# Output-projection phase: deferred second-half sums, a second PSUM tile for the FFN products, batched stores, earlier wT loads, and double-buffered wo blocks

A Trainium2 kernel in Tile, reviewed for correctness before it was run.

## The reference

~~~python
import numpy as np
import jax
import jax.numpy as jnp
def _softmax(x, axis=-1):
    return jax.nn.softmax(x, axis=axis)
def _gelu(x):
    return jax.nn.gelu(x, approximate=True)
def _silu(x):
    return jax.nn.silu(x)
def _sigmoid(x):
    return jax.nn.sigmoid(x)
def _layernorm(x, axis=-1, eps=1e-05):
    m = jnp.mean(x, axis=axis, keepdims=True)
    v = jnp.var(x, axis=axis, keepdims=True)
    return (x - m) / jnp.sqrt(v + eps)
def _scatter_add(tgt, idx, src, axis=0):
    return tgt.at[idx].add(src)
def _segment_sum(src, seg, n):
    return jax.ops.segment_sum(src, seg, n)
kernel_name = 'mk_recurrent_d1_jaxref_r4_9e49bf'
def setup_inputs(seed: int=0):
    np.random.seed(seed)
    _w = jnp.asarray
    def _L0_attn_setup():
        import jax, jax.numpy as jnp
        import numpy as np
        B, N, H = (2, 1024, 512)
        NH, HD = (16, 128)
        BLK = 64
        EPS = 1e-06
        def _lightning_attn(x, slope_rate, w_qkv, w_gate, w_out, norm_w):
            b, n, _ = x.shape
            h, d = (NH, HD)
            nb = n // BLK
            qkv = jax.nn.silu(jnp.einsum('bnf,of->bno', x, w_qkv))
            qkv = qkv.reshape(b, n, h, 3 * d)
            q, k, v = jnp.split(qkv, 3, axis=-1)
            q = q.transpose(0, 2, 1, 3)
            k = k.transpose(0, 2, 1, 3)
            v = v.transpose(0, 2, 1, 3)
            s = slope_rate.astype(jnp.float32)
            arr = jnp.arange(1, BLK + 1, dtype=jnp.float32)
            q_decay = jnp.exp(-s * arr[:, None])
            k_decay = jnp.exp(-s * (BLK - arr)[:, None])
            idx = arr[:, None] - arr[None, :]
            diag_decay = jnp.where(idx >= 0, jnp.exp(-s * idx), 0.0)
            block_decay = jnp.exp(-s * BLK)
            qb = q.reshape(b, h, nb, BLK, d).transpose(2, 0, 1, 3, 4)
            kb = k.reshape(b, h, nb, BLK, d).transpose(2, 0, 1, 3, 4)
            vb = v.reshape(b, h, nb, BLK, d).transpose(2, 0, 1, 3, 4)
            def step(kv, blk):
                qi, ki, vi = blk
                o_inter = jnp.einsum('bhmd,bhde->bhme', qi * q_decay, kv)
                qk = jnp.einsum('bhmd,bhnd->bhmn', qi, ki) * diag_decay
                o_intra = jnp.einsum('bhmn,bhne->bhme', qk, vi)
                kv_new = block_decay * kv + jnp.einsum('bhmd,bhme->bhde', ki * k_decay, vi)
                return (kv_new, o_inter + o_intra)
            kv0 = jnp.zeros((b, h, d, d), dtype=jnp.float32)
            _, out = jax.lax.scan(step, kv0, (qb, kb, vb))
            out = out.transpose(1, 2, 0, 3, 4).reshape(b, h, n, d)
            out = out.transpose(0, 2, 1, 3).reshape(b, n, h * d)
            var = jnp.mean(out * out, axis=-1, keepdims=True)
            out = norm_w * (out * jax.lax.rsqrt(var + EPS))
            gate = jax.nn.sigmoid(jnp.einsum('bnf,of->bno', x, w_gate))
            return jnp.einsum('bno,fo->bnf', gate * out, w_out)
        key = jax.random.key(seed)
        ks = jax.random.split(key, 5)
        scale = 0.02
        x = jax.random.normal(ks[0], (B, N, H), dtype=jnp.float32)
        slopes = (1.0 / 2.0 ** (8.0 * np.arange(1, NH + 1) / NH)).astype(np.float32)
        slope_rate = jnp.asarray(slopes).reshape(NH, 1, 1)
        w_qkv = jax.random.normal(ks[1], (3 * NH * HD, H), dtype=jnp.float32) * scale
        w_gate = jax.random.normal(ks[2], (NH * HD, H), dtype=jnp.float32) * scale
        w_out = jax.random.normal(ks[3], (H, NH * HD), dtype=jnp.float32) * scale
        norm_w = jnp.ones((NH * HD,), dtype=jnp.float32)
        return {'hidden_states': x, 'slope_rate': slope_rate, 'w_qkv': w_qkv, 'w_gate': w_gate, 'w_out': w_out, 'norm_w': norm_w}
    _L0_attn_in = _L0_attn_setup()
    def _L0_ffn_setup():
        import jax, jax.numpy as jnp
        import numpy as np
        TOP_K = 8
        key = jax.random.key(seed)
        k1, k2, k3 = jax.random.split(key, 3)
        B, S, H, E = (4, 1024, 512, 64)
        hidden_states = jax.random.normal(k1, (B, S, H), dtype=jnp.float32)
        router_weight = jax.random.normal(k2, (E, H), dtype=jnp.float32)
        router_bias = jnp.zeros((E,), dtype=jnp.float32)
        expert_bias = jax.random.normal(k3, (E, H), dtype=jnp.float32) * 0.1
        return {'hidden_states': hidden_states, 'router_weight': router_weight, 'router_bias': router_bias, 'expert_bias': expert_bias}
    _L0_ffn_in = _L0_ffn_setup()
    _d = {'L0_attn_hidden_states': _L0_attn_in['hidden_states'], 'L0_attn_slope_rate': _L0_attn_in['slope_rate'], 'L0_attn_w_qkv': _L0_attn_in['w_qkv'], 'L0_attn_w_gate': _L0_attn_in['w_gate'], 'L0_attn_w_out': _L0_attn_in['w_out'], 'L0_attn_norm_w': _L0_attn_in['norm_w'], 'L0_ffn_router_weight': _L0_ffn_in['router_weight'], 'L0_ffn_router_bias': _L0_ffn_in['router_bias'], 'L0_ffn_expert_bias': _L0_ffn_in['expert_bias']}
    _x0 = _d['L0_attn_hidden_states']
    _d['L0_attn_hidden_states'] = jax.random.normal(jax.random.fold_in(jax.random.key(seed), 1), (4, 512, 512), dtype=_x0.dtype)
    del _x0
    return _d
def reference(L0_attn_hidden_states, L0_attn_slope_rate, L0_attn_w_qkv, L0_attn_w_gate, L0_attn_w_out, L0_attn_norm_w, L0_ffn_router_weight, L0_ffn_router_bias, L0_ffn_expert_bias):
    def _L0_attn_ref(hidden_states, slope_rate, w_qkv, w_gate, w_out, norm_w):
        import jax, jax.numpy as jnp
        import numpy as np
        B, N, H = (2, 1024, 512)
        NH, HD = (16, 128)
        BLK = 64
        EPS = 1e-06
        def _lightning_attn(x, slope_rate, w_qkv, w_gate, w_out, norm_w):
            b, n, _ = x.shape
            h, d = (NH, HD)
            nb = n // BLK
            qkv = jax.nn.silu(jnp.einsum('bnf,of->bno', x, w_qkv))
            qkv = qkv.reshape(b, n, h, 3 * d)
            q, k, v = jnp.split(qkv, 3, axis=-1)
            q = q.transpose(0, 2, 1, 3)
            k = k.transpose(0, 2, 1, 3)
            v = v.transpose(0, 2, 1, 3)
            s = slope_rate.astype(jnp.float32)
            arr = jnp.arange(1, BLK + 1, dtype=jnp.float32)
            q_decay = jnp.exp(-s * arr[:, None])
            k_decay = jnp.exp(-s * (BLK - arr)[:, None])
            idx = arr[:, None] - arr[None, :]
            diag_decay = jnp.where(idx >= 0, jnp.exp(-s * idx), 0.0)
            block_decay = jnp.exp(-s * BLK)
            qb = q.reshape(b, h, nb, BLK, d).transpose(2, 0, 1, 3, 4)
            kb = k.reshape(b, h, nb, BLK, d).transpose(2, 0, 1, 3, 4)
            vb = v.reshape(b, h, nb, BLK, d).transpose(2, 0, 1, 3, 4)
            def step(kv, blk):
                qi, ki, vi = blk
                o_inter = jnp.einsum('bhmd,bhde->bhme', qi * q_decay, kv)
                qk = jnp.einsum('bhmd,bhnd->bhmn', qi, ki) * diag_decay
                o_intra = jnp.einsum('bhmn,bhne->bhme', qk, vi)
                kv_new = block_decay * kv + jnp.einsum('bhmd,bhme->bhde', ki * k_decay, vi)
                return (kv_new, o_inter + o_intra)
            kv0 = jnp.zeros((b, h, d, d), dtype=jnp.float32)
            _, out = jax.lax.scan(step, kv0, (qb, kb, vb))
            out = out.transpose(1, 2, 0, 3, 4).reshape(b, h, n, d)
            out = out.transpose(0, 2, 1, 3).reshape(b, n, h * d)
            var = jnp.mean(out * out, axis=-1, keepdims=True)
            out = norm_w * (out * jax.lax.rsqrt(var + EPS))
            gate = jax.nn.sigmoid(jnp.einsum('bnf,of->bno', x, w_gate))
            return jnp.einsum('bno,fo->bnf', gate * out, w_out)
        return _lightning_attn(hidden_states, slope_rate, w_qkv, w_gate, w_out, norm_w)
    def _L0_ffn_ref(hidden_states, router_weight, router_bias, expert_bias):
        import jax, jax.numpy as jnp
        import numpy as np
        TOP_K = 8
        B, S, H = hidden_states.shape
        flat = hidden_states.reshape(B * S, H)
        logits = jnp.einsum('th,eh->te', flat, router_weight) + router_bias
        scores = jax.nn.softmax(logits, axis=-1)
        topk_w, topk_idx = jax.lax.top_k(scores, TOP_K)
        gathered_bias = expert_bias[topk_idx]
        out = flat * jnp.sum(topk_w, axis=-1, keepdims=True) + jnp.einsum('tk,tkh->th', topk_w, gathered_bias)
        return out.reshape(B, S, H)
    x = L0_attn_hidden_states
    xn = _layernorm(x, axis=-1)
    s = _L0_attn_ref(xn, L0_attn_slope_rate, L0_attn_w_qkv, L0_attn_w_gate, L0_attn_w_out, L0_attn_norm_w)
    g = _silu(_L0_ffn_ref(xn, L0_ffn_router_weight, L0_ffn_router_bias, L0_ffn_expert_bias))
    x = x + s * g
    return x
_drawn_inputs = setup_inputs
def setup_inputs(seed=0):
    import zlib
    import numpy as np
    out = dict(_drawn_inputs(seed))
    spreads = {'L0_attn_norm_w': (1.0, 0.2), 'L0_ffn_router_bias': (0.0, 0.1)}
    factors = {}
    for name, (base, spread) in spreads.items():
        noise = np.random.default_rng([zlib.crc32(name.encode()), seed]).standard_normal(out[name].shape)
        drawn = base * np.exp(spread * noise) if base else spread * noise
        out[name] = jnp.asarray(drawn.astype(out[name].dtype))
    for name, factor in factors.items():
        out[name] = (out[name] * factor).astype(out[name].dtype)
    return out
~~~

## The kernel before

This version passed the check below.

Parts that the change does not touch are left out, as marked.

~~~python
from contextlib import ExitStack
import concourse.bass as bass
import concourse.tile as tile
from concourse import mybir
from concourse._compat import with_exitstack
from concourse.masks import make_identity
F32 = mybir.dt.float32
F32R = mybir.dt.float32r
AF = mybir.ActivationFunctionType
ALU = mybir.AluOpType
AX = mybir.AxisListType
P = 128
NH = 16
GH = 2
NG = NH // GH
PB = 2
TOP_K = 8
LN_EPS = 1e-05
RMS_EPS = 1e-06
WARM = 32
PASSES = ((0, 0), (0, 1), (1, 0))
PRODUCTS = (
# ... lines 23 to 44 left out
):
    nc = tc.nc
    T, F = x.shape
    FC = F // P
    E = expert_b.shape[0]
    N = 512
    B = T // N
    NT = N // P
    KC = FC // 2
    VH = NH // 4
    VW = VH * P
    PSUM = bass.MemoryType.PSUM
    DRAM = bass.MemoryType.DRAM
    def pool(stack, name, bufs=1, **kw):
        return stack.enter_context(tc.tile_pool(name=name, bufs=bufs, **kw))
# ... lines 60 to 67 left out
    ps_mm = pool(ctx, "ps_mm", 4, space=PSUM)
    ps_sc = pool(ctx, "ps_sc", 3, space=PSUM)
    ps_o = pool(ctx, "ps_o", 1, space=PSUM)
    def tok(b, t):
        return bass.ds(b * N + t * P, P)
# ... lines 73 to 76 left out
    slopes = const.tile([P, NH], F32, tag="slopes", name="slopes")
    rb = const.tile([P, E], F32, tag="rb", name="rb")
    rw = const.tile([P, FC, E], F32, tag="rw", name="rw")
    nw = const.tile([P, NH], F32, tag="nw", name="nw")
    ident = const.tile([P, P], F32, tag="ident", name="ident")
    ones = const.tile([P, 1], F32, tag="ones", name="ones")
    mhalf = const.tile([P, NT], F32, tag="mhalf", name="mhalf")
    W = 2 * P
    decay_row = const.tile([NH, W], F32, tag="decay_row", name="decay_row")
    by_row = const.tile([P, 2], F32, tag="rest_of", name="rest_of")
    rest_of, slope_of = by_row[:, 0:1], by_row[0:NH, 1:2]
    kdecay = const.tile([P, NH], F32, tag="kdecay", name="kdecay")
    bdecay = const.tile([P, NH], F32, tag="bdecay", name="bdecay")
    rows_d = dram.tile([NH, W], F32, tag="decay_rows", name="decay_rows_d")
    decay_d = [dram.tile([P, W], F32, tag=f"decay{h}", name=f"decay_{h}") for h in range(NH)]
    v_d = {
        (b, g): dram.tile([NT, P, VW], F32, tag=f"v{b}_{g}", name=f"v_{b}_{g}")
        for b in range(B) for g in range(NH // VH)
    }
    xf_d = [dram.tile([P, PB, FC, P], F32, tag=f"xf{t}", name=f"xfd_{t}") for t in range(NT)]
    scores_d = [dram.tile([P, NT, E], F32, tag=f"sc{b}", name=f"scd_{b}") for b in range(B)]
    wT_d = [dram.tile([P, NT, P], F32, tag=f"wT{b}", name=f"wTd_{b}") for b in range(B)]
    blocks_d = {
        n: dram.tile([P, NT, 2, KC, P], F32, tag=f"b{n}", name=f"bd_{n}") for _, n, _, _ in PRODUCTS
    }
    NM, NQ, H2 = len(PRODUCTS), NG // 2, F // 2
    y_d = {
        (p, m, q): dram.tile([P, 2, N], F32, tag=f"y{p}_{m}_{q}", name=f"y_{p}_{m}_{q}")
        for p in range(B // PB) for m in range(NM) for q in range(NQ)
    }
    wo_d = [dram.tile([P, NM, NQ, H2], F32, tag=f"wo{j}", name=f"wo_{j}") for j in range(2)]
# ... lines 108 to 111 left out
    def warm_up(n):
        ps = ps_o.tile([P, P], F32, tag="o", name="warm")
# ... lines 114 to 134 left out
    stats = [const.tile([P, NT, 2], F32, tag=f"stats{b}", name=f"stats{b}") for b in range(B)]
    rstd_of = [const.tile([P, NT, PB], F32, tag=f"rstd{p}", name=f"rstd{p}") for p in range(B // PB)]
    rstd = [rstd_of[b // PB][:, :, b % PB] for b in range(B)]
    rms = [const.tile([P, NT], F32, tag=f"rms{b}", name=f"rms{b}") for b in range(B)]
    sumw = [const.tile([P, NT], F32, tag=f"sumw{b}", name=f"sumw{b}") for b in range(B)]
    xb_stack = ExitStack()
    XN = [n for _, n, _, _ in PRODUCTS]
    NX = 4
# ... lines 143 to 145 left out
    def block(p, i, xpool, slot):
        n = XN[i]
        blocks[p, n] = xpool.tile([P, NT, 2, KC, P], F32R, tag=f"x{slot}", name=f"blk_{n}_{p}")
    def load_block(p, i):
        nc.sync.dma_start(out=blocks[p, XN[i]].bitcast(F32), in_=blocks_d[XN[i]])
    scores, wT, sq = {}, {}, {}
    def normalise(dst, src, b, t):
        nc.vector.tensor_scalar(
            dst, src, stats[b][:, t, 0:1], rstd[b][:, t : t + 1], ALU.subtract, ALU.mult
        )
    def rsqrt(dst, var, scale, eps, name):
        n = dst.shape[1]
        v = small.tile([P, NT], F32, tag="var", name=f"v_{name}")
        nc.vector.tensor_scalar(v[:, 0:n], var, scale, eps, ALU.mult, ALU.add)
        nc.gpsimd.tensor_tensor(dst, v[:, 0:n], mhalf[:, 0:n], ALU.pow)
    xts = {}
    def load_x(stage, b, t, bufs=None):
        xt = stage.tile([P, F], F32, tag="x", name=f"x_{b}_{t}", bufs=bufs)
        nc.sync.dma_start(out=xt, in_=x[tok(b, t), :])
        xts[b, t] = xt
    def layer_norms(p, t, apart=False):
        var = small.tile([P, PB], F32, tag="lnvar", name=f"lnv_{p}_{t}")
        for j in range(PB):
            b = p * PB + j
            st = small.tile([P, nc.vector.BN_STATS_DIM], F32, tag="bn", name=f"bn_{b}_{t}")
            nc.vector.bn_stats(st, xts[b, t])
            nc.vector.bn_aggr(stats[b][:, t, :], st)
            nc.vector.tensor_scalar(
                var[:, j : j + 1], stats[b][:, t, 1:2], 1.0, LN_EPS, ALU.mult, ALU.add
            )
            if apart:
# ... lines 177 to 185 left out
    def transpose(stage, p, j, t, copy=True):
        b = p * PB + j
        if j == 0:
            xfs[p, t] = stage.tile([P, PB, FC, P], F32, tag="xf", name=f"xf_{p}_{t}", bufs=2)
        pt = ps_sc.tile([P, FC, P], F32, tag="sc", name=f"pt_{b}_{t}")
        for c in range(FC):
            nc.tensor.transpose(pt[:, c, :], xts[b, t][:, bass.ts(c, P)], ident)
        if copy:
            nc.scalar.copy(xfs[p, t][:, j], pt)
# ... lines 195 to 212 left out
    def combine(stage, p, t, eng, again=""):
        src = {}
        def sums():
            s = stage.tile([P, 4, KC, P], F32, tag="ts", name=f"ts_{p}_{t}{again}", bufs=1)
# ... lines 217 to 220 left out
        def split(which):
            split_blocks(p, t, eng, [(n, src[n]) for n in XN if n[0] == which])
        return sums, lambda: split("B"), lambda: split("T")
    def plain(p, t, eng):
        b11, b12, b21, b22 = halves(xfs[p, t])
        split_blocks(p, t, eng, (("B11", b11), ("T1", b12), ("B21", b21), ("B22", b22)))
    def load_xf(stage, t):
        p = 0
        xfs[p, t] = stage.tile([P, PB, FC, P], F32, tag="xf", name=f"xf_again_{p}_{t}", bufs=2)
# ... lines 230 to 234 left out
    def logits(stage, p, t, js=range(PB)):
        if t == 0 and 0 in js:
            scores[p] = stage.tile([P, PB, NT, E], F32, tag="scores", name=f"scores_{p}", bufs=2)
        if 0 in js:
            lg[p, t] = ps_sc.tile([P, PB, E], F32, tag="sc", name=f"lg_{p}_{t}")
# ... lines 240 to 247 left out
        nc.vector.tensor_tensor(
            scores[p][:, :, t, :], ps, rb[:, None, :].to_broadcast([P, PB, E]), ALU.add
        )
    def scores_less(p, what):
        sc = scores[p].rearrange("p b t e -> p (b t) e")
        if what == "top":
            scores[p, "top"] = small.tile([P, PB * NT], F32, tag="top", name=f"top_{p}", bufs=2)
            nc.vector.reduce_max(scores[p, "top"], sc, axis=AX.X)
        else:
            top = scores[p, "top"][:, :, None].to_broadcast([P, PB * NT, E])
            nc.vector.tensor_tensor(sc, sc, top, ALU.subtract)
    def scores_exp():
        for p in range(B // PB):
# ... lines 261 to 263 left out
    def routing(stage):
        sc, best, rest, den, both = ({} for _ in range(5))
        full = lambda a: a[:, :, None].to_broadcast([P, NT, E])
        def load():
            for b in range(B):
                sc[b] = stage.tile([P, NT, E], F32, tag="scores", name=f"scores_in_{b}", bufs=B)
                nc.sync.dma_start(out=sc[b], in_=scores_d[b])
        def total(b):
            den[b] = small.tile([P, NT], F32, tag="den", name=f"den_{b}")
            nc.vector.reduce_sum(den[b], sc[b], axis=AX.X)
            nc.vector.reciprocal(den[b], den[b])
        def norm(b):
            nc.vector.tensor_tensor(sc[b], sc[b], full(den[b]), ALU.mult)
        def best_of(b, t):
            if t == 0:
                best[b] = small.tile([P, NT, TOP_K], F32, tag="best", name=f"best_{b}")
                rest[b] = stage.tile([P, NT, E], F32, tag="rest", name=f"rest_{b}", bufs=1)
            nc.vector.max(best[b][:, t, :], sc[b][:, t, :])
            nc.vector.match_replace(rest[b][:, t, :], best[b][:, t, :], sc[b][:, t, :], 0.0)
        def keep(b):
            nc.vector.reduce_sum(sumw[b], best[b], axis=AX.X)
            nc.vector.tensor_tensor(sc[b], sc[b], rest[b], ALU.subtract)
        def high(b):
            both[b] = stage.tile([P, NT, 2, E], F32, tag="both", name=f"wboth_{b}", bufs=1)
            den[b] = small.tile([P, NT, E], F32R, tag="whi", name=f"whi_{b}", bufs=1)
            nc.vector.tensor_copy(den[b], sc[b])
        def high_copy(b):
            nc.vector.tensor_copy(both[b][:, :, 0, :], den[b].bitcast(F32))
        def low(b):
            nc.vector.tensor_tensor(both[b][:, :, 1, :], sc[b], den[b].bitcast(F32), ALU.subtract)
        def turn(b):
            pw = ps_sc.tile([P, NT, P], F32, tag="sc", name=f"pw_{b}")
            for t in range(NT):
                nc.tensor.transpose(pw[:, t, :], both[b][:, t].rearrange("p a e -> p (a e)"), ident)
            w = stage.tile([P, NT, P], F32R, tag="wT", name=f"wT_{b}", bufs=1)
# ... lines 299 to 307 left out
    class Weights:
# ... lines 309 to 312 left out
        def load(self):
            w = self.width
            self.raw = self.rawp.tile([P, 2, 2, w], F32, tag="raw", name=f"raw_{self.name}")
            todo = self.loads(self.raw)
            def some(n=len(todo)):
                for dst, src in [todo.pop(0) for _ in range(n)]:
                    nc.sync.dma_start(out=dst, in_=src)
            return some
        def sum_of(self, i, eng):
            r = self.raw
            if self.pieces:
                self.sum[i] = self.sump.tile([P, self.width], F32, tag=f"sum{i}", name=f"sum{i}_{self.name}")
            elif i == 0:
                self.whole = self.sump.tile([P, 4, self.width], F32, tag="sum", name=f"sum_{self.name}")
                self.sum = [self.whole[:, j] for j in range(4)]
            s = self.sum
            a, b, op = (
                (r[:, 1, 0], r[:, 1, 1], ALU.add),
                (s[0], r[:, 0, 0], ALU.subtract),
                (r[:, 0, 0], r[:, 1, 0], ALU.subtract),
                (r[:, 0, 1], s[1], ALU.subtract),
            )[i]
            m = 2 if self.pieces and eng is nc.gpsimd else 1
            for j in range(m):
                c = bass.ts(j, self.width // m)
                eng.tensor_tensor(s[i][:, c], a[:, c], b[:, c], op)
        def place(self, n):
            self.of[n] = self.wp.tile([P, 2, self.width], F32R, tag="w", name=f"w_{n}_{self.name}")
        def split_one(self, n, eng, piece=None, hi=False):
# ... lines 342 to 344 left out
            for i in (0, 1) if piece is None else (piece,):
                c = bass.ts(i, self.width // 2)
                if hi:
                    split_hi(self.of[n][:, 0, c], src[:, c])
# ... lines 349 to 351 left out
        def splits(self, lo_engines):
            w, r, s, wp = self.width, self.raw, self.whole, self.wp
            n = self.name
            wa = wp.tile([P, 2, 2, w], F32R, tag="wa", name=f"wa_{n}")
            wb = wp.tile([P, 2, w], F32R, tag="wb", name=f"wb_{n}")
            ws = wp.tile([P, 2, 4, w], F32R, tag="ws", name=f"ws_{n}")
# ... lines 358 to 371 left out
    def unit(name, operands, c11, rest, after):
        banks = [None] * 3
        s = {}
        def temp(tag):
            s[tag] = wk.tile([P, N], F32, tag=tag, name=f"{tag}_{name}", bufs=2 if tag == "a" else 1)
            return s[tag]
        def add(dst, bank, what):
            nc.vector.tensor_tensor(dst, bank, what, ALU.add)
        for i, (wn, xn, k, first) in enumerate(PRODUCTS):
            if i < 3:
                banks[k] = ps_mm.tile([P, N], F32, tag="mm", name=f"u{k}_{name}")
            ps = banks[k]
            for c in range(KC):
                for n, (wi, xi) in enumerate(PASSES):
                    lhsT, rhs = operands(wn, xn, wi, xi, c)
                    nc.tensor.matmul(
                        ps, lhsT, rhs, start=(first and c == 0 and n == 0),
                        stop=(c == KC - 1 and n == len(PASSES) - 1),
                        skip_group_check=not first,
                    )
            if i == 0:
                nc.scalar.copy(temp("s1"), ps)
            elif i == 1:
                add(temp("a"), ps, s["s1"])
            elif i == 2:
                add(temp("e"), ps, s["a"])
            elif i == 3:
                c11(ps)
            else:
                dst, then = rest[i - 4]()
                add(dst, ps, s["e" if i == 4 else "a"])
                then(dst)
            for f in after[i]:
                f()
    def plain_unit(name, operands, sink, after):
        for i in range(2):
            ps = [ps_mm.tile([P, N], F32, tag="mm", name=f"d{i}{j}_{name}") for j in range(2)]
            for k in range(2):
                for j in range(2):
                    xn = (("B11", "T1"), ("B21", "B22"))[k][j]
                    for c in range(KC):
                        for n, (wi, xi) in enumerate(PASSES):
                            lhsT, rhs = operands(f"A{i + 1}{k + 1}", xn, wi, xi, c)
                            nc.tensor.matmul(
                                ps[j], lhsT, rhs, start=(k == 0 and c == 0 and n == 0),
                                stop=(k == 1 and c == KC - 1 and n == len(PASSES) - 1),
                            )
                    if k == 1:
# ... lines 420 to 423 left out
    def nothing():
        return [[] for _ in PRODUCTS]
    def silu_of(dst, src, then=None):
        nc.scalar.activation(dst, src, AF.Silu)
        if then is not None:
            then()
    def v_weights(p, g, rawp, sump, wp):
        def loads(raw):
            r = raw.rearrange("p i k (c w) -> p i k c w", c=KC)
            per = VH // GH
            return [
                (r[:, i, k, :, bass.ts(j, GH * P)], w_v[(2 * g + i) * per + j][:, bass.ts(k, KC)])
                for i in range(2) for k in range(2) for j in range(per)
            ]
        return Weights(f"v_{p}_{g}", KC * VW, rawp, sump, wp, loads, True)
    def v_unit(p, g, t, w, outp, after, direct=False):
        name = f"v_{p}_{g}_{t}"
        def operands(wn, xn, wi, xi, c):
            return blocks[p, xn][:, t, xi, c], w.of[wn][:, wi, bass.ts(c, VW)]
        def sink(i, j):
            dst = outp.tile([P, VW], F32, tag="vout", name=f"vo{i}{j}_{name}")
            def store():
                nc.sync.dma_start(out=v_d[p * PB + j, 2 * g + i][t], in_=dst)
            return dst, lambda src: silu_of(dst, src, store)
        if direct:
            plain_unit(name, operands, lambda i, j, ps: sink(i, j)[1](ps), after)
# ... lines 450 to 462 left out
    def head_operands(p, w):
        def operands(wn, xn, wi, xi, c):
            return w.of[wn][:, wi, bass.ts(c, P)], blocks[p, xn][:, :, xi, c]
        return operands
    def qk_unit(p, h, w, attp, after):
        b0 = p * PB
        def sink(to, tag, j):
            def make():
                dst = attp.tile([P, N], F32, tag=tag, name=f"{tag}_{b0 + j}_{h}", bufs=3)
                to[b0 + j, h] = dst
                return dst, lambda src: silu_of(dst, src)
            return make
        unit(
# ... lines 476 to 478 left out
    def gate_unit(p, g, w, attp, after):
        b0, h = p * PB, g * GH
        def sink(j, i):
            def make():
                if (b0, h) not in gts:
                    for i2 in range(GH):
                        for j2 in range(PB):
                            s = (b0 + j2, h + i2)
                            gts[s] = attp.tile([P, N], F32, tag="gate", name="gt_%d_%d" % s, bufs=6)
                dst = gts[b0 + j, h + i]
                return dst, lambda src: nc.scalar.activation(dst, src, AF.Sigmoid)
            return make
        unit(
# ... lines 492 to 494 left out
    def load_v(p, h, attp):
        for j in reversed(range(PB)):
            b = p * PB + j
            vin[b, h] = attp.tile([P, NT, P], F32, tag="vin", name=f"vin_{b}_{h}", bufs=5)
            src = v_d[b, h // VH].rearrange("t p w -> p t w")
            nc.sync.dma_start(out=vin[b, h], in_=src[:, :, bass.ts(h % VH, P)])
    def load_decay(p, h, attp):
        dec[p, h] = attp.tile([P, 2, P], F32, tag="dec", name=f"dec_{p}_{h}", bufs=3)
# ... lines 503 to 509 left out
    def scores_qk(b, h, attp, psum=(ps_sc, "sc")):
        s, d = (b, h), dec[b // PB, h]
        q, k = chunks(qs[s]), chunks(ks[s])
        pa = ps_sc.tile([P, NT, P], F32, tag="sc", name=f"sa_{b}_{h}")
        for c in range(NT):
            nc.tensor.matmul(pa[:, c], k[:, c], q[:, c], start=True, stop=True)
        pk = psum[0].tile([P, NT - 1, P], F32, tag=psum[1], name=f"kt_{b}_{h}")
        for c in range(NT - 1):
            nc.tensor.transpose(pk[:, c], k[:, c], ident)
        at[s] = attp.tile([P, NT, P], F32, tag="at", name=f"at_{b}_{h}")
# ... lines 520 to 522 left out
        kd[s] = attp.tile([P, NT - 1, P], F32, tag="kd", name=f"kd_{b}_{h}")
        nc.scalar.activation(kd[s], pk, AF.Copy, scale=kdecay[:, h : h + 1])
        qd[s] = attp.tile([P, NT - 1, P], F32, tag="qd", name=f"qd_{b}_{h}")
# ... lines 526 to 530 left out
    def states(b, h, attp):
        s = (b, h)
        ps = ps_sc.tile([P, NT - 1, P], F32, tag="sc", name=f"ss_{b}_{h}")
        for c in range(NT - 1):
            nc.tensor.matmul(ps[:, c], kd[s][:, c], v_of(b, h, c), start=True, stop=True)
        r = attp.tile([P, NT - 1, P], F32, tag="st", name=f"st_{b}_{h}")
        nc.scalar.copy(r[:, 0], ps[:, 0])
        for c in range(1, NT - 1):
            nc.vector.scalar_tensor_tensor(
                r[:, c], r[:, c - 1], bdecay[:, h : h + 1], ps[:, c], ALU.mult, ALU.add
            )
        st[s] = r
    AN, BN = ([n[i] for n in PRODUCTS] for i in range(2))
    yb, ysums = {}, []
    def keep_y(b, h, y, attp):
# ... lines 546 to 550 left out
        def sum_of(n, a, b, op):
            yb[n] = attp.tile([P, N], F32, tag="ysum", name=f"y{n}_{p}_{g}", bufs=3)
            nc.vector.tensor_tensor(yb[n], yb[a], yb[b], op)
            store(n)
        if n in AN:
            store(n)
        for last, *what in (
            ("A11", "S3", "A11", "A21", ALU.subtract), ("A12", "S1", "A21", "A22", ALU.add),
            ("A12", "S2", "S1", "A11", ALU.subtract), ("A12", "S4", "A12", "S2", ALU.subtract),
        ):
            if n == last:
                ysums.append(lambda what=what: sum_of(*what))
    wosums = {}
    def load_wo_blocks(g, stage):
        w = wosums[g] = stage.tile([P, NM + 1, H2], F32, tag="wo", name=f"wosum_{g}", bufs=1)
        for i, n in enumerate(BN + ["B12"]):
            if n[0] == "B":
                k, j = int(n[1]) - 1, int(n[2]) - 1
                nc.sync.dma_start(out=w[:, i], in_=w_o[g][:, k, bass.ts(j, H2)])
    def sum_wo(g):
        w = wosums[g]
        of = {n: w[:, i] for i, n in enumerate(BN + ["B12"])}
        def sum_of(n, a, b):
            nc.vector.tensor_tensor(of[n], of[a], of[b], ALU.subtract)
            if n == "T4":
                nc.sync.dma_start(out=wo_d[g // NQ][:, :, g % NQ], in_=w[:, 0:NM])
        sums = ("T1", "B12", "B11"), ("T2", "B22", "T1"), ("T3", "B22", "B12"), ("T4", "B21", "T2")
        return [lambda a=a: sum_of(*a) for a in sums]
    def attend(b, h, attp, psum=(ps_o, "o")):
        s = (b, h)
        po = psum[0].tile([P, N], F32, tag=psum[1], name=f"o_{b}_{h}")
# ... lines 582 to 586 left out
        y = attp.tile([P, N], F32, tag="y", name=f"y_{b}_{h}", bufs=4)
        nc.vector.scalar_tensor_tensor(y, po, nw[:, h : h + 1], gts[s], ALU.mult, ALU.mult)
        keep_y(b, h, y, attp)
        if h == 0:
            sq[b] = wk.tile([P, N], F32, tag="sqs", name=f"sqs_{b}")
            nc.scalar.activation(sq[b], po, AF.Square)
        else:
            s1 = attp.tile([P, N], F32, tag="sqt", name=f"sq_{b}_{h}", bufs=1)
            nc.scalar.activation(s1, po, AF.Square)
            nc.gpsimd.tensor_tensor(sq[b], sq[b], s1, ALU.add)
    def attention(p, h, attp):
        b0, b1 = p * PB, p * PB + 1
        now = nothing()
        now[1] = [
            lambda: scores_qk(b1, h, attp), lambda: scores_qk(b0, h, attp, (ps_o, "o")),
        ]
        now[3] = [lambda: states(b1, h, attp), lambda: states(b0, h, attp)]
        now[6] = [lambda: attend(b1, h, attp), lambda: attend(b0, h, attp, (ps_sc, "sc"))]
        return now
    def sum_squares(b):
        ps = ps_sc.tile([P, NT], F32, tag="sc", name=f"ssq_{b}")
        for t in range(NT):
            nc.tensor.matmul(
                ps[:, t : t + 1], sq[b][:, bass.ts(t, P)], ones, start=True, stop=True
            )
        rsqrt(rms[b], ps, 1.0 / (NH * P), RMS_EPS, f"rms{b}")
    gates, ebs = {}, []
    def load_eb(outp):
        ebs.append(outp.tile([P, F], F32, tag="x", name="raw_eb", bufs=PB * NT))
        nc.sync.dma_start(out=ebs[0][0:E, :], in_=expert_b)
        nc.sync.dma_start(out=ebs[0][E : 2 * E, :], in_=expert_b)
    def split_eb(outp):
        raw = ebs.pop()
        ebs.append(outp.tile([P, 2, F], F32R, tag="ebs", name="ebs", bufs=1))
        split_hi(ebs[0][:, 0, :], raw)
        split_lo(nc.gpsimd, ebs[0][:, 1, :], raw, ebs[0][:, 0, :])
    def load_wT(b, outp):
        wT[b] = outp.tile([P, NT, P], F32R, tag="wT", name=f"wTin_{b}", bufs=2)
        nc.sync.dma_start(out=wT[b].bitcast(F32), in_=wT_d[b])
    def ffn(b, t, outp):
        u = outp.tile([P, F], F32, tag="u", name=f"u_{b}_{t}", bufs=PB * NT)
        normalise(u, xts[b, t], b, t)
        pu = ps_o.tile([P, F], F32, tag="o", name=f"pu_{b}_{t}")
        for i in range(2):
            nc.tensor.matmul(pu, wT[b][:, t, :], ebs[0][:, i, :], start=(i == 0), stop=(i == 1))
        gates[b, t] = u, pu
    def silu_gate(b, t):
        u, pu = gates[b, t]
        nc.vector.scalar_tensor_tensor(u, u, sumw[b][:, t : t + 1], pu, ALU.mult, ALU.add)
        nc.scalar.activation(u, u, AF.Silu)
        gates[b, t] = u
    op = op2 = late = None
    wos = {}
    def load_y(n, pool_):
        p, m, q = n // (NM * NQ), n // NQ % NM, n % NQ
        tag = "raw" if pool_ is hpools["raw"] else "in"
        y = pool_.tile([P, 2, N], F32, tag=tag, name=f"yin_{p}_{m}_{q}")
        nc.sync.dma_start(out=y, in_=y_d[p, m, q])
        return y
    def split_y(n, pool_, y):
        tag, bufs = ("ws", None) if pool_ is hpools["w"] else ("yr", 2 if pool_ is op2 else 1)
        yr = pool_.tile([P, 2, 2, N], F32R, tag=tag, name=f"yr_{n}", bufs=bufs)
# ... lines 649 to 651 left out
    def load_wo(m, j):
        w = op.tile([P, NQ, H2], F32, tag="in", name=f"woin_{m}_{j}")
        nc.sync.dma_start(out=w, in_=wo_d[j][:, m])
        return w
    def split_wo(m, j, w):
        pool_, tag = (
            (op, f"w{m}{j}") if m == 0 else (xa, f"x{2 * m - 2 + j}") if m < 3 else (late, f"w{min(m % 6, m)}{j}")
        )
        if m == 6:
            tag = f"w3{j}"
        wr = pool_.tile([P, 2, NQ, H2], F32R, tag=tag, name=f"wr_{m}_{j}", bufs=1)
        split_hi(wr[:, 0], w)
        for i in range(2):
            c = bass.ts(i, NQ // 2)
            split_lo(nc.vector if m else nc.gpsimd, wr[:, 1, c], w[:, c], wr[:, 0, c])
        wos[m, j] = wr
    stores = []
    def finish(b, t, src, j, m, last):
        u, xt, c = gates[b, t], xts[b, t], bass.ts(j, H2)
        tail_ = last and m == NM - 1
        nc.vector.scalar_tensor_tensor(u[:, c], src, rms[b][:, t : t + 1], u[:, c], ALU.mult, ALU.mult)
        (nc.vector if tail_ else nc.gpsimd).tensor_tensor(u[:, c], u[:, c], xt[:, c], ALU.add)
        if tail_:
            (nc.scalar if t % 2 else nc.sync).dma_start(out=out[tok(b, t), c], in_=u[:, c])
        elif last or m > 4:
            d = c if last else slice(0, F)
            stores.append(lambda: nc.sync.dma_start(out=out[tok(b, t), d], in_=u[:, d]))
    ochain = {}
    def o_sums(p, m, x, ps, ts, last):
        b0 = p * PB
        name = f"o{m}{x}_{p}"
        def temp(n, pool_, tag, bufs=None):
            k = 4 if tag == "sum" else 2
            ochain[n, x] = pool_.tile([P, k, H2], F32, tag=tag, name=f"{n}_{name}", bufs=bufs)[:, 0:2]
            return ochain[n, x]
        def add(dst, what, i=slice(0, 2)):
            nc.vector.tensor_tensor(dst[:, i], ps[:, i], ochain[what, x][:, i], ALU.add)
        s1 = (wk, "s1", 1) if x == 0 else (late, "s1b", 1) if p or m else (hpools["sum"], "sum", None)
        if m == 0:
            nc.scalar.copy(temp("s1", *s1), ps)
        elif m == 1:
            add(temp("a", wk, "a", 2), "s1")
        elif m == 2:
            add(temp("e", wk, *(("e", 1) if x == 0 else ("sqs", 2))), "a")
        else:
            i2, j2 = ((0, 0), (1, 1), (0, 1), (1, 0))[m - 3]
            dst = (lambda: ps, lambda: ochain["e", x], lambda: temp("c", *s1), lambda: ochain["a", x])[m - 3]()
            for i in ts:
                if m > 3:
                    add(dst, "e" if m == 4 else "a", slice(i, i + 1))
                finish(b0 + i2, 2 * x + i, dst[:, i], j2, m, last)
    NP = B // PB
    NV = NH // VH // 2
    NP_FIRST = 2
    def prepare(stage, p, t):
        first = (p, t) == (0, 0)
        def turn():
            for j in range(PB):
                transpose(stage, p, j, t)
            if p == 0:
                nc.sync.dma_start(out=xf_d[t], in_=xfs[p, t])
        if p == 0 and t < NP_FIRST:
            sums = (lambda: plain(p, t, nc.vector if t == 0 else nc.gpsimd)), lambda: None, lambda: None
        else:
            sums = combine(stage, p, t, nc.gpsimd)
        def route_logits():
            logits(stage, p, t)
        return {
            "stats": lambda: layer_norms(p, t, first), "norms": lambda: normalise_x(p, t),
            "turn": turn, "sums": sums[0], "plain": sums[1], "more": sums[2], "logits": route_logits,
        }
    def h_units(p, stack):
# ... lines 724 to 752 left out
    again = [(p, t) for p in reversed(range(NP)) for t in range(NT)]
    n1 = len(tiles)
    prep = [prepare(stage, p, t) for p, t in tiles]
    load_pair(stage, 0, 0)
# ... lines 757 to 768 left out
    sig = small.tile([P, NT], F32, tag="var", name="table")
    warm_up(WARM)
    for i, n in enumerate(XN):
        block(0, i, xa if i < NX else xb, i)
        blocks[1, n] = blocks[0, n]
    for n in ["A21"] + [n for n, _, _, _ in PRODUCTS]:
        ws[0].place(n)
    make_decays()
# ... lines 777 to 798 left out
    for k, (p, t) in enumerate(tiles + again):
# ... lines 800 to 805 left out
        if k + 1 < n1:
# ... lines 807 to 809 left out
            if k == 0:
                after[1].insert(0, prep[2]["stats"])
            after[1].append(prep[k + 1]["sums"])
            if k + 2 < n1:
                if k:
# ... lines 815 to 841 left out
        if n1 < k <= n1 + NT:
            sums, split_plain, split_sums = combine(stage, 0, k - n1 - 1, nc.gpsimd, "r")
            after[1] += [sums, split_plain]
            after[4].append(split_sums)
        if k == NP_FIRST:
            after[0].append(keep_rows)
        if n1 + NT < k < n1 + 2 * NT:
            for j in range(1, len(PRODUCTS)):
                h = (k - n1 - NT - 1) * (len(PRODUCTS) - 1) + j - 1
                if h < NH:
                    after[j].append(lambda h=h: keep_decay(h))
# ... lines 853 to 865 left out
    xc_stack = ExitStack()
    steps = [(p, m, g) for p in range(NP) for m in range(NM) for g in range(NG)]
    parts, ys = [], []
    nload = nsplit = 0
    def ahead(i, loads, splits):
        nonlocal nload, nsplit
        while 2 * nload < min(i + loads, len(steps)):
            if nload in (5, 6, 9):
                from_ = hpools["raw"]
            else:
                from_ = op if nload == 2 else op2 if nload < 12 or nload % 4 > 1 else late
            ys.append(load_y(nload, from_))
            nload += 1
        while 2 * nsplit < min(i + splits, len(steps)):
            if nsplit in (2, 3, 6, 7):
                from_ = hpools["w"]
            else:
                from_ = late if nsplit > 9 and nsplit % 3 == 1 else op2
            yr = split_y(nsplit, from_, ys[nsplit])
            parts.extend(yr[:, :, k] for k in range(2))
# ... lines 886 to 891 left out
    pending, later = None, []
    nu = len(todo) // NP
    for i, (p, kind, n, w) in enumerate(todo):
        after = nothing()
        for j, f in enumerate(later):
            after[5].append(f)
        later = []
        if i + 2 < len(todo):
            todo[i + 2][3].load()()
        if i + 1 < len(todo):
            weight_steps(todo[i + 1][3], after)
        if pending is not None:
# ... lines 904 to 908 left out
        if i >= 3:
            for j in range(len(PRODUCTS)):
                if route_steps and 1 <= j <= 4:
                    after[j].append(route_steps.pop(0))
        if nu - len(XN) + NX <= i < nu:
            if xc is None:
                rb_stack.close()
                xc = right(xc_stack, "xc")
            m = i - (nu - len(XN) + NX)
            block(1, m, xc, m)
            load_block(1, m)
# ... lines 920 to 925 left out
        for j in (1, 3, 5):
            if ysums:
                after[j].append(ysums.pop(0))
        if i == nu - 1:
            for m in range(NX):
                def anew(m=m):
                    block(1, len(XN) - NX + m, xa, m)
                    load_block(1, len(XN) - NX + m)
                after[m].append(anew)
        if i == nu:
# ... lines 936 to 939 left out
        if i in (nu + 4, nu + 8):
            after[5].append(lambda j=(i - nu) // 4 - 1: split_wo(0, j, win.pop(0)))
        if i == nu + 10:
            win += [load_wo(1, j) for j in range(2)]
        if i == len(todo) - 1:
            def more():
                nonlocal op2
# ... lines 947 to 953 left out
        else:
            qk_unit(p, n, w, attp, after)
            pending = (p, n)
            if n + 1 < NH or p + 1 < NP:
                nxt = (p, n + 1) if n + 1 < NH else (p + 1, 0)
                load_v(*nxt, attp)
                load_decay(*nxt, attp)
    b1, b0 = B - 1, B - 2
    hl = NH - 1
    last_steps = [
        [lambda: scores_qk(b1, hl, attp), lambda: scores_qk(b0, hl, attp, (ps_o, "o"))],
        [lambda: states(b1, hl, attp), lambda: states(b0, hl, attp)],
        [lambda: attend(b1, hl, attp), lambda: attend(b0, hl, attp, (ps_sc, "sc"))],
    ]
    late_stack = ExitStack()
    TAIL = 3
    for f in later:
        f()
    accs, tail = {}, []
    tiles_at = {}
    for b in range(B):
        for t in range(NT):
            tiles_at.setdefault((20, NM * NG + 1)[b // PB] + 8 * (b % PB) + 2 * t, []).append((b, t))
    def o_group(acc, m, g, yr, t):
        first = PRODUCTS[m][3]
        for n, (wi, yi) in enumerate(PASSES):
            nc.tensor.matmul(
                acc[t // 2][:, t % 2], yr[:, yi, bass.ts(t, P)], wos[m, g // NQ][:, wi, g % NQ],
                start=(first and g == 0 and n == 0 and t % 2 == 0), stop=(g == NG - 1 and n == len(PASSES) - 1),
                skip_group_check=True,
            )
    made = {u: u for u in range(1, NM)} | {NM + 3: 3, NM + 6: 6}
    order = [(u, j) for u in sorted(made) for j in range(2)]
    for i, (p, m, g) in enumerate(steps):
        last = p == NP - 1
        if i == 6:
            while ysums:
                ysums.pop(0)()
        if i == 16:
            ha_stack.close()
            hw_stack.close()
            late = right(late_stack, "late", 2)
        ahead(i, 9 if i == 15 else 10, 5)
        if i == 16:
            load_eb(late)
        while stores:
            stores.pop(0)()
        if g == 0:
            k, first = PRODUCTS[m][2:]
            if m < 3:
                q, tag = (ps_sc, "sc") if k == 2 else (ps_mm, "mm")
                accs[k] = [q.tile([P, 2, H2], F32, tag=tag, name=f"acc{k}{x}_{p}") for x in range(2)]
            acc = accs[k]
        for j, f in ((2, 0), (5, 1)):
            u = i // NG + 1
            if g == j and u in made:
                split_wo(made[u], f, win.pop(0))
                nxt = order.index((u, f)) + 2
                if nxt < len(order):
                    win.append(load_wo(made[order[nxt][0]], order[nxt][1]))
        if i == 18:
            split_eb(late)
        for b, t in tiles_at.get(i + 4, ()):
            if t == 0:
                load_wT(b, late)
            load_x(late, b, t, PB * NT)
        for b, t in tiles_at.get(i - 1, ()):
            silu_gate(b, t)
        yr = parts.pop(0)
        if last and m == NM - 1 and g >= NG - TAIL:
            tail.append(yr)
            if g == NG - 1:
                for t in range(NT):
                    for n in range(TAIL):
                        o_group(acc, m, NG - TAIL + n, tail[n], t)
                    o_sums(p, m, t // 2, acc[t // 2], (t % 2,), True)
        else:
            for t in range(NT):
                o_group(acc, m, g, yr, t)
            if g == NG - 1:
                for j in range(2):
                    o_sums(p, m, j, acc[j], (0, 1), last)
        if i in (1, 3, 5):
            for f in last_steps[i // 2]:
                f()
        if i in (8, 10):
            sum_squares((b0, b1)[i // 2 - 4])
        for b, t in tiles_at.get(i, ()):
            ffn(b, t, late)
    late_stack.close()
    o_stack.close()
def kernel(**inputs):
    import numpy as _np
    import concourse.bacc as _bacc
# ... lines 1048 to 1052 left out
    F = x.shape[-1]
    FC = F // P
# ... lines 1055 to 1072 left out
    args = [
        nc.dram_tensor(k, v.shape, _mybir.dt.from_np(v.dtype), kind="ExternalInput").ap()
        for k, v in arrays.items()
    ]
    T = arrays["in_x_dram"].shape[0]
    args.append(nc.dram_tensor("out_dram", (T, F), F32, kind="ExternalOutput").ap())
# ... lines 1079 to 1084 left out
~~~

## The change

The change aims to keep the tensor engine fed in the output phase. The second half of each product's evacuation (`o_sums` for `j=1`) moves behind the next product's first group, unless that product uses the same accumulator. The third `ps_sc` slot becomes a second landing place for the FFN matmuls on odd tiles. The vector adds of two token tiles merge into one instruction, stores go out once per product at `g == 3`, `wT` is loaded two steps earlier, and the wo block sums get two buffers.

~~~diff
--- before.py
+++ after.py
@@ -561,9 +561,9 @@
             if n == last:
                 ysums.append(lambda what=what: sum_of(*what))
     wosums = {}
     def load_wo_blocks(g, stage):
-        w = wosums[g] = stage.tile([P, NM + 1, H2], F32, tag="wo", name=f"wosum_{g}", bufs=1)
+        w = wosums[g] = stage.tile([P, NM + 1, H2], F32, tag="wo", name=f"wosum_{g}", bufs=2)
         for i, n in enumerate(BN + ["B12"]):
             if n[0] == "B":
                 k, j = int(n[1]) - 1, int(n[2]) - 1
                 nc.sync.dma_start(out=w[:, i], in_=w_o[g][:, k, bass.ts(j, H2)])
@@ -625,12 +625,13 @@
         nc.sync.dma_start(out=wT[b].bitcast(F32), in_=wT_d[b])
     def ffn(b, t, outp):
         u = outp.tile([P, F], F32, tag="u", name=f"u_{b}_{t}", bufs=PB * NT)
         normalise(u, xts[b, t], b, t)
-        pu = ps_o.tile([P, F], F32, tag="o", name=f"pu_{b}_{t}")
+        pu = spare[0] if t % 2 else ps_o.tile([P, F], F32, tag="o", name=f"pu_{b}_{t}")
         for i in range(2):
             nc.tensor.matmul(pu, wT[b][:, t, :], ebs[0][:, i, :], start=(i == 0), stop=(i == 1))
         gates[b, t] = u, pu
+    spare = []
     def silu_gate(b, t):
         u, pu = gates[b, t]
         nc.vector.scalar_tensor_tensor(u, u, sumw[b][:, t : t + 1], pu, ALU.mult, ALU.add)
         nc.scalar.activation(u, u, AF.Silu)
@@ -695,11 +696,11 @@
             add(temp("e", wk, *(("e", 1) if x == 0 else ("sqs", 2))), "a")
         else:
             i2, j2 = ((0, 0), (1, 1), (0, 1), (1, 0))[m - 3]
             dst = (lambda: ps, lambda: ochain["e", x], lambda: temp("c", *s1), lambda: ochain["a", x])[m - 3]()
+            if m > 3:
+                add(dst, "e" if m == 4 else "a", slice(ts[0], ts[-1] + 1))
             for i in ts:
-                if m > 3:
-                    add(dst, "e" if m == 4 else "a", slice(i, i + 1))
                 finish(b0 + i2, 2 * x + i, dst[:, i], j2, m, last)
     NP = B // PB
     NV = NH // VH // 2
     NP_FIRST = 2
@@ -968,9 +969,9 @@
     late_stack = ExitStack()
     TAIL = 3
     for f in later:
         f()
-    accs, tail = {}, []
+    accs, tail, sums = {}, [], []
     tiles_at = {}
     for b in range(B):
         for t in range(NT):
             tiles_at.setdefault((20, NM * NG + 1)[b // PB] + 8 * (b % PB) + 2 * t, []).append((b, t))
@@ -995,14 +996,16 @@
             late = right(late_stack, "late", 2)
         ahead(i, 9 if i == 15 else 10, 5)
         if i == 16:
             load_eb(late)
-        while stores:
+        while stores and g == 3:
             stores.pop(0)()
         if g == 0:
             k, first = PRODUCTS[m][2:]
             if m < 3:
                 q, tag = (ps_sc, "sc") if k == 2 else (ps_mm, "mm")
+                if k == 2:
+                    spare[:] = [ps_sc.tile([P, F], F32, tag="sc", name=f"spare_{p}")]
                 accs[k] = [q.tile([P, 2, H2], F32, tag=tag, name=f"acc{k}{x}_{p}") for x in range(2)]
             acc = accs[k]
         for j, f in ((2, 0), (5, 1)):
             u = i // NG + 1
@@ -1012,11 +1015,12 @@
                 if nxt < len(order):
                     win.append(load_wo(made[order[nxt][0]], order[nxt][1]))
         if i == 18:
             split_eb(late)
+        for b, t in tiles_at.get(i + 6, ()) if i > 16 else tiles_at[20]:
+            if t == 0 and i >= 16:
+                load_wT(b, late)
         for b, t in tiles_at.get(i + 4, ()):
-            if t == 0:
-                load_wT(b, late)
             load_x(late, b, t, PB * NT)
         for b, t in tiles_at.get(i - 1, ()):
             silu_gate(b, t)
         yr = parts.pop(0)
@@ -1031,9 +1035,12 @@
             for t in range(NT):
                 o_group(acc, m, g, yr, t)
             if g == NG - 1:
                 for j in range(2):
-                    o_sums(p, m, j, acc[j], (0, 1), last)
+                    sums.append(lambda p=p, m=m, j=j, a=acc[j], last=last: o_sums(p, m, j, a, (0, 1), last))
+                sums.pop(0)()
+        if sums and (g == 0 or i + 1 < len(steps) and PRODUCTS[steps[i + 1][1]][2] == k):
+            sums.pop(0)()
         if i in (1, 3, 5):
             for f in last_steps[i // 2]:
                 f()
         if i in (8, 10):
~~~

## The check

The check is the build for the chip, then a run in the instruction-level simulator with its race detector on. The run must end, and the outputs must be finite and agree with the reference within bounds. The ways it can end:

A. it passes
B. a data race: two accesses to the same memory (SBUF, PSUM or DRAM) that nothing orders, a PSUM bank conflict among them
C. a semaphore race: a wait that different increments can meet, or an increment or clear that is not ordered with a wait and can change what the wait sees
D. deadlock or hang: instructions wait on each other for ever, whether the build finds the cycle, the simulator stops, or the run times out
E. NaN or inf turns up in an output or on the way
F. wrong values: finite, but they differ from the reference by more than the check allows
G. a read of memory that was never written or still holds another tile's data, or an access out of bounds
H. the build refuses the kernel: no space, an operand or instruction that the hardware rules do not allow, or a check of the builder such as low-precision accumulation
I. the chip stops the program with an error

## The review, before the run

**PSUM slots.** `ps_mm` has 4 slots, `ps_sc` 3 and `ps_o` 1.
- Accumulators with k = 0 and 1 take four `mm` slots, and k = 2 takes two `sc` slots. The spare takes the third.
- The other late `sc` users are `sum_squares` at i = 8 and 10 and the last head at i = 1, 3, 5. All come before the spare's first write at i = 22.
- If product 2 owns k = 2, `spare_1` is made at i = 72. The p = 1 FFN ends at i = 71, so it is never written and takes no slot. `spare_0` lives until `silu_gate` at i = 72, while the p = 1 accumulators take the two slots freed after i = 48. No slot cycle follows.

**Spare reuse.** It is written at 22 and read at 23, written at 26 and read at 27, and so on. It is one tile, so the WAR order is tracked, and `start=(i == 0)` restarts accumulation each time. As the Trainium skill's "PSUM — Partial Sum Buffer" says, that start clears bits across a whole bank; the spare has its own bank.

**Deferred read against the next write of a bank.** When the next product shares k, the sum is popped at once. Otherwise it is popped at g == 0 of the next product, before any third product writes. The lambda binds `p, m, j, a, last`, and order per x is kept. The last product uses the tail path, so nothing stays in `sums`.

**Merged add.** `slice(ts[0], ts[-1] + 1)` is 0:2 normally and one column in the tail. Values are unchanged.

**Stores.** p = 0 rows drain at i = 51 and 59. The `u` slots are needed from 57 (four free after 51) and from 65. For p = 1, product 5 is queued by 104 and drained at 107. Nothing is lost.

**wT.** Loads fall at i = 16, 22, 51 and 59. With bufs=2, both reused slots are free by then.

**wo blocks.** The tile is 8 × 256 × 4 = 8 KiB per partition, so the pool grows by 8 KiB. The routing tiles in view (scores 4, rest 1, both 2, wT 2 KiB) plus 16 give about 25 KiB, if they share a pool. The `xc` pool opened after `rb_stack.close()` holds three 8 KiB blocks, or 24. The Trainium skill's "SBUF — State Buffer" gives about 208 KiB usable per partition. The pool sizes are out of view, so this stays a real space risk.

**Least trusted: the lifetime of `ochain["s1", 1]` for p = 0.** Its source is
`s1 = ... (late, "s1b", 1) if p or m else (hpools["sum"], "sum", None)`.
- Product 0, x = 1 therefore puts its copy in the head-weight pool. Product 1 reads it with `add(temp("a", wk, "a", 2), "s1")`.
- Before the change that read was traced at i = 15. At the top of i = 16 the code runs `ha_stack.close()`, `hw_stack.close()` and `late = right(late_stack, "late", 2)`.
- Now product 1's j = 1 sum is appended at i = 15. The first three products own three different accumulators, so the same-k clause does not fire.
- The sum is popped at the end of i = 16 under `g == 0`. By then the pool appears closed, and `late` has been opened and written by `load_eb`, `load_wT`, `load_x` and perhaps `split_y`.

The hidden `h_units(p, stack)` would have to put `sum` on another stack to save it. The `raw` and `w` uses in `ahead` all end by i = 15, which suggests the whole head pool set closes at 16.

The outcome depends on how a closed pool is treated. A builder check would refuse the access. A release fixed at the close would let a `late` tile take the bytes, giving a stale read or a race. A release that waits for all accessors could pass, because the add depends on nothing in `late`; it deadlocks only if opening the pool blocks later work.

**Numerics.** There are no new roundings.

Chances: A 0.27, B 0.05, C 0.005, D 0.10, E 0.01, F 0.04, G 0.19, H 0.33, I 0.005.

Forecast: H.

## The result

The version deadlocked.

~~~text
DeadlockException: Deadlock detected!
  line 1086, in kernel: with _tile.TileContext(nc) as tc:
~~~

## The repair

A later version passed the same check. Against the failing version:

~~~diff
--- before.py
+++ after.py
@@ -968,19 +968,19 @@
     ]
     late_stack = ExitStack()
     TAIL = 3
     for f in later:
         f()
     accs, tail, sums = {}, [], []
     tiles_at = {}
     for b in range(B):
         for t in range(NT):
-            tiles_at.setdefault((20, NM * NG + 1)[b // PB] + 8 * (b % PB) + 2 * t, []).append((b, t))
+            tiles_at.setdefault((20, NM * NG - 1)[b // PB] + 8 * (b % PB) + 2 * t, []).append((b, t))
     def o_group(acc, m, g, yr, t):
         first = PRODUCTS[m][3]
         for n, (wi, yi) in enumerate(PASSES):
             nc.tensor.matmul(
                 acc[t // 2][:, t % 2], yr[:, yi, bass.ts(t, P)], wos[m, g // NQ][:, wi, g % NQ],
                 start=(first and g == 0 and n == 0 and t % 2 == 0), stop=(g == NG - 1 and n == len(PASSES) - 1),
                 skip_group_check=True,
             )
     made = {u: u for u in range(1, NM)} | {NM + 3: 3, NM + 6: 6}
@@ -1032,19 +1032,19 @@
                         o_group(acc, m, NG - TAIL + n, tail[n], t)
                     o_sums(p, m, t // 2, acc[t // 2], (t % 2,), True)
         else:
             for t in range(NT):
                 o_group(acc, m, g, yr, t)
             if g == NG - 1:
                 for j in range(2):
                     sums.append(lambda p=p, m=m, j=j, a=acc[j], last=last: o_sums(p, m, j, a, (0, 1), last))
                 sums.pop(0)()
-        if sums and (g == 0 or i + 1 < len(steps) and PRODUCTS[steps[i + 1][1]][2] == k):
+        if sums and (g == 0 or m < 2 or i + 1 < len(steps) and PRODUCTS[steps[i + 1][1]][2] == k):
             sums.pop(0)()
         if i in (1, 3, 5):
             for f in last_steps[i // 2]:
                 f()
         if i in (8, 10):
             sum_squares((b0, b1)[i // 2 - 4])
         for b, t in tiles_at.get(i, ()):
             ffn(b, t, late)
     late_stack.close()
~~~

## Which parts matter

Each of these was run through the same check:

- only the part of the repair at lines 977 to 977 (from `tiles_at.setdefault((20, NM * NG + 1)[b // PB] + 8 * (b % PB) + 2 * t,`) of the failing version: deadlocked, as before
- only the part of the repair at lines 1041 to 1041 (from `if sums and (g == 0 or i + 1 < len(steps) and PRODUCTS[steps[i + 1][1]`) of the failing version: passed the check

## Why

**The line.** The failing version queues the second half of the sums of every product but the last, and runs it one step later unless the next product uses the same accumulator:

`if sums and (g == 0 or i + 1 < len(steps) and PRODUCTS[steps[i + 1][1]][2] == k):`

The runs of parts decide that this line matters. Changing it alone, by adding `m < 2`, passes. Four deferred sums are affected: products 0 and 1, for p = 0 and p = 1.

**Which of the four.** A step is i = 56p + 8m + g, because `NM` is 7 and `NG` is 8.
- For p = 0, m = 0, x = 1, the copy goes to a tile from `(hpools["sum"], "sum", None)`. The deferral moves it from i = 7 to i = 8.
- For p = 0, m = 1, x = 1, `add(temp("a", wk, "a", 2), "s1")` is the last reader of that tile. The deferral moves it from i = 15 to i = 16. The first three products own three accumulators, so the same-`k` clause does not run it earlier.
- For p = 1, both sums use `late` and `wk`, and no visible stack closes between their old and new places.

Only the second of these crosses a visible pool boundary. At the top of i = 16 the code runs `ha_stack.close()`, `hw_stack.close()` and `late = right(late_stack, "late", 2)`.

**Code order at i = 16.**
1. The stacks close and `late` opens.
2. `ahead(16, 10, 5)` makes y load 12, since 24 < 26. It is not below 12 and 12 % 4 is 0, so it goes to `late`.
3. The same call makes y split 10, since 20 < 21. Here 10 % 3 is 1, so it also goes to `late`.
4. `load_eb(late)`, `load_wT(0, late)` and the first `load_x` follow.
5. The matmul groups of product 2 follow.
6. `sums.pop(0)()` runs last and issues the add.

On this reading the waiter is `late`, which is opened and first written at the top of the step, and the holder is the `s1` tile of the closed `sum` pool. Its release depends on every accessor, and the add is one of them. So a pool opened early in the step needs space whose release follows an add traced at the end of that step. In the passing version the add was traced at i = 15, before the close.

The build stops as the `TileContext` is left, where scheduling and slot allocation take place: `DeadlockException: Deadlock detected!`.

**What is not settled.** The add's own operands come from earlier steps, so the chain above closes only if something keeps the add behind the opening of `late`. The opening may hold its place in code order, or work waiting for `late` may sit ahead of the add on an engine. The message names neither a tile nor an instruction. `h_units` is left out, so the placement of `sum` on a stack that closes at 16 is inferred. No run separates m = 0 from m = 1, or p = 0 from p = 1.

**The repair.** With `m < 2`, products 0 and 1 finish both halves at i = 7 and 15 for p = 0. The `sum` tile then has its last reader before the close. On this reading it is a cure, because the lifetime ends where the pool does. Deferral stays for the later products. If the reading is right, a narrower condition, `m == 1 and p == 0`, should be enough (not run).

**What does not decide it.** Moving the FFN tiles from `NM * NG + 1` to `NM * NG - 1` alone still deadlocked, and it is not needed with the other line. The second wo buffer, the spare PSUM tile, the merged add, the batched stores and the earlier `wT` loads all remain in the version that passed with only the condition changed.

## On a chip

The build stops before any program exists, so this version cannot run on a chip, and no run shows what a forced program would do. The message and the place it is raised show a scheduling failure at build time, and nothing shown points to a rule of the hardware being broken.

## The review in hindsight

The review named the probable cause and chose another letter. Its "Least trusted" section counted the add from i = 15 to i = 16 and set it against `ha_stack.close()`, `hw_stack.close()` and the opening of `late`.

What went wrong was the weight given to the last branch: "A release that waits for all accessors could pass, because the add depends on nothing in `late`". That is right about the add's operands, and the review had already placed the add behind the opening of `late` and the writes into it, but it did not carry that order into this branch. The deadlock was left to a condition that the evidence still leaves open: "it deadlocks only if opening the pool blocks later work".

Tile makes one release per tile, and that release depends on all its accessors. That made the waiting release the first branch to follow. It put the holder after the waiter in code order, and slot deadlocks are found at the build, which pointed to D. A builder check that refuses access to a closed pool was listed first; nothing in the code as printed or in Tile's rules supported it.

The forecast for H also took in the space risk of the second wo buffer. The run with only the condition changed keeps that buffer and passes, so the space sufficed. The closed suspicions about the spare PSUM tile, stores, `wT` loads and merged add agree with that same run.

## What to carry to other kernels

When a change defers work by one loop step, list every tile the deferred work reads or writes and find where each tile's pool closes. If a close and the opening of a new pool fall between the old place and the new one, the new pool may wait for a reader that comes later in the code. Run such work before the close, as the `m < 2` condition did here. A deferral that crosses no pool boundary still needs its slots and their order checked.
